# A change to a kernel

A Trainium2 kernel in raw Bass. Each change is traced through the code before it is run; then its result is given, and at the end why.

## The inputs

The reference program's inputs, by name, type and shape:

~~~text
x: float32 [8, 128, 128]
ctx_1024: float32 [8, 128, 128]
L0_attn_in_proj_w: float32 [512, 128]
L0_attn_conv_w: float32 [256, 1, 4]
L0_attn_conv_bias: float32 [256]
L0_attn_x_proj_w: float32 [40, 256]
L0_attn_dt_proj_w: float32 [256, 8]
L0_attn_dt_proj_bias: float32 [256]
L0_attn_A_log: float32 [256, 16]
L0_attn_D_skip: float32 [256]
L0_attn_convb_w: float32 [256, 1, 4]
L0_attn_convb_bias: float32 [256]
L0_attn_x_proj_b_w: float32 [40, 256]
L0_attn_dt_proj_b_w: float32 [256, 8]
L0_attn_dt_proj_b_bias: float32 [256]
L0_attn_A_b_log: float32 [256, 16]
L0_attn_D_b_skip: float32 [256]
L0_attn_out_proj_w: float32 [128, 256]
L0_xattn_Wq: float32 [128, 128]
L0_xattn_Wk: float32 [128, 128]
L0_xattn_Wv: float32 [128, 128]
L0_xattn_Wo: float32 [128, 128]
L0_ffn_gate_w: float32 [128, 8]
L0_ffn_w1: float32 [8, 128, 512]
L0_ffn_w2: float32 [8, 512, 128]
~~~

## The kernel

This version passes the check below. Parts that the changes do not touch are left out, as marked.

~~~python
from contextlib import ExitStack
import concourse.bass as bass
from concourse import mybir
F32 = mybir.dt.float32
BF16 = mybir.dt.bfloat16
U32 = mybir.dt.uint32
ALU = mybir.AluOpType
ACT = mybir.ActivationFunctionType
AX = mybir.AxisListType
P = 128
BANK = 512
EPS = 1e-5
def decoder_layer_kernel(nc, x, ctx_1024, in_proj_w, conv_w, conv_bias, x_proj_w, dt_proj_w, dt_proj_bias,
                         A_log, D_skip, convb_w, convb_bias, x_proj_b_w, dt_proj_b_w, dt_proj_b_bias,
                         A_b_log, D_b_skip, out_proj_w, Wq, Wk, Wv, Wo, gate_w, w1, w2, out):
    B, S, D = x.shape
    T = B * S
    TH = T // 2
    HB = B // 2
    DI = in_proj_w.shape[0] // 2
    NH = DI // P
    N = A_log.shape[1]
    R = dt_proj_w.shape[1]
    K = conv_w.shape[2]
    PAD = K - 1
    SP = S + 2 * PAD
    B3, C0, DT0 = 3 * N, 64, 96
    XM = DT0 + R
    VB = 6
    HEADS = 16
    DH = D // HEADS
    GH = 4
    CH = 8
    LAST = 2 * B + 6
    ROUTE0 = 2 * B + 3
    E = gate_w.shape[1]
    F = w1.shape[2]
    FC = F // P
    CAP = 160
    HC = CAP // 2
    SLOTS = E * CAP
    ST = SLOTS // P
    SCALE = float(DH) ** -0.5
    assert S == P and D == P and TH == BANK and NH == 2 and CH * S == 2 * BANK
    d_slots = nc.dram_tensor("dispatched_tokens", (SLOTS + T, D), F32).ap()
    d_expert = nc.dram_tensor("expert_outputs", (SLOTS + P, D), F32).ap()
    with ExitStack() as ctx:
        def sb(name, shape, dt=F32):
            return ctx.enter_context(nc.sbuf_tensor(name, shape, dt))
        def sem(name):
            return ctx.enter_context(nc.semaphore(name))
        bank = ctx.enter_context(nc.psum_tensor("bank", [P, 8, BANK], F32))
        ident = sb("ident", [P, P])
        x_tok = sb("x_tok", [P, B, D])
        ctx_tok = sb("ctx_tok", [P, B, D])
# ... lines 56 to 72 left out
        winT = sb("winT", [P, 2 * NH, P])
        woutT = sb("woutT", [P, NH, D])
        xprojT = sb("xprojT", [P, 2, NH, XM])
        dtT = sb("dtT", [P, 2, NH, P])
        qkvT = sb("qkvT", [P, 3, D])
        woT = sb("woT", [P, HEADS // GH, D])
        diag_d = sb("diag_d", [P, 2, NH, P])
        sel = sb("sel", [B3, N, P], BF16)
        uT = sb("uT", [P, 2, NH, T])
        szT = sb("szT", [P, NH, T])
        sel_id = sb("sel_id", [B3, N])
        parts = sb("parts", [B3, 2, T], BF16)
        rows = sb("rows", [P, T])
        c_col = sb("c_col", [P, 2, B, N])
        acc = sb("acc", [P, VB, DI])
        y_part = wkT[:, :, :, :].rearrange("p a k d -> p a (k d)")
        soft_t = sb("soft_t", [P, T])
        delta = sb("delta", [P, 2, NH, T])
        du = uT
        arena = sb("arena", [P, 12, T])
        head_mask = sb("head_mask", [P, GH])
        k_maskT = sb("k_maskT", [P, B, GH, S])
        k_flat = k_maskT[:, :, :, :].rearrange("p b j k -> p (b j k)")
        v_pad = delta[:, :, :, :].rearrange("p a h t -> p (a h t)").rearrange("p (b h e) -> p b h e", b=B, h=HEADS)
        x1 = x_tok
        x2 = ctx_tok
        stats = sb("stats", [P, B, 6])
        moments = sb("moments", [P, B, 2])
        rstd = sb("rstd", [P, B])
        neg_half = sb("neg_half", [P, B])
        soft_buf = k_flat.rearrange("p (c t) -> p c t", t=T)
        soft = [[(soft_buf[:, 2 * h, :], soft_buf[:, 2 * h + 1, :], arena[:, 8 + h, :]) for h in range(NH)],
                [(soft_buf[:, 2 * h, :], soft_buf[:, 2 * h + 1, :], soft_buf[:, 2 * h, :]) for h in range(NH)]]
        soft_rest = [[soft_t[:, :], arena[:, 10, :]], [soft_t[:, :], soft_t[:, :]]]
        rmax = sb("rmax", [P, 2, CH])
        rsum = sb("rsum", [P, 2, CH])
        route = sb("route", [P, 3, B, E])
        route_b = sb("route_b", [P, 8, B])
        zeros = sb("zeros", [P, D])
        tri = sb("tri", [P, P], BF16)
        ones = sb("ones", [P, P], BF16)
        route_mask_bf = sb("route_mask_bf", [P, B, E], BF16)
        rev_e = sb("rev_e", [P, B, E])
        dump = sb("dump", [P, B])
        slot_u = sb("slot_u", [P, B], U32)
        take_u = sb("take_u", [P, B], U32)
        wk = arena[:, 8, :].rearrange("p (a k d) -> p a k d", a=2, k=K)
        u_pre = delta[:, 1, :, :]
        xi = k_flat[:, 0:B * SP].rearrange("p (b s) -> p b s", b=B)
        ctxT = arena[:, 10, :]
        dA = [[arena[:, 2 * (g % 2) + h, :] for h in range(NH)] for g in range(2)]
        dBx = [[arena[:, 4 + 2 * (g % 2) + h, :] for h in range(NH)] for g in range(2)]
        hs = [[arena[:, 8 + 2 * (g % 2) + h, :] for h in range(NH)] for g in range(2)]
        wo_pad = arena[:, 11, 0:BANK].rearrange("p (h e) -> p h e", h=HEADS)
        rests = soft_t[0:2 * N, :]
        y_rest = arena[:, 0, 0:BANK]
        yzT = uT[:, 0, :, :]
        res1 = arena[:, 8, :].rearrange("p (b d) -> p b d", b=B)
        x1T = arena[:, 9, :]
        qT = arena[:, 10, :]
        prob = [arena[:, c, :].rearrange("p (h k) -> p h k", h=CH) for c in range(3)]
        probT = [arena[:, 3 + c, :].rearrange("p (h k) -> p h k", h=CH) for c in range(2)]
        outT = [arena[:, 6, BANK * c:BANK * c + BANK] for c in range(2)]
        res2 = arena[:, 8, :].rearrange("p (b d) -> p b d", b=B)
        x2T = arena[:, 9, :]
        xe = arena[:, 0:2, :].rearrange("p a t -> p (a t)")[:, 0:SLOTS].rearrange("p (j d) -> p j d", j=ST)
        xeT = arena[:, 2:4, :].rearrange("p a t -> p (a t)")[:, 0:SLOTS]
        eoT = [arena[:, 9, CAP * k:CAP * k + CAP] for k in range(2)]
        hid = [arena[:, 4 + e, 0:FC * CAP].rearrange("p (c s) -> p c s", c=FC) for e in range(2)]
        eo = arena[:, 6:8, :].rearrange("p a (e s d) -> p (a e) s d", s=2, d=D)
        back = arena[:, 10, :].rearrange("p (b d) -> p b d", b=B)
        res3 = arena[:, 8, :].rearrange("p (b d) -> p b d", b=B)
        y_out = arena[:, 11, :].rearrange("p (b d) -> p b d", b=B)
        mamba_in = [(conv_w, conv_bias, x_proj_w, dt_proj_w, dt_proj_bias, A_log, D_skip),
                    (convb_w, convb_bias, x_proj_b_w, dt_proj_b_w, dt_proj_b_bias, A_b_log, D_b_skip)]
        def col(vec, h):
            return vec_cols[:, NH * vec + h:NH * vec + h + 1]
        x_in, win_in, small_in, wout_in = sem("x_in"), sem("win_in"), sem("small_in"), sem("wout_in")
        conv_w_in, small_gp_in = sem("conv_w_in"), sem("small_gp_in")
        ctx_in, attn_w_in, moe_w_in = sem("ctx_in"), sem("attn_w_in"), sem("moe_w_in")
        full = [sem(f"bank{i}_full") for i in range(8)]
        read = [sem(f"bank{i}_read") for i in range(8)]
        dve, act, pool = sem("dve_steps"), sem("act_steps"), sem("pool_steps")
        ident_ok, consts_ok, dtw_ok, pads_ok = sem("ident_ok"), sem("consts_ok"), sem("dtw_ok"), sem("pads_ok")
        wk_ok, diag_ok, sel_ok, head_mask_ok = sem("wk_ok"), sem("diag_ok"), sem("sel_ok"), sem("head_mask_ok")
        dt_rows_ok, parts_ok, a_exp, a_ok = sem("dt_rows_ok"), sem("parts_ok"), sem("a_exp"), sem("a_ok")
        rest_added, sel_id_ok = sem("rest_added"), sem("sel_id_ok")
        xpad_ok, conv_ok, silu_ok, e_used = sem("xproj_pad_ok"), sem("conv_ok"), sem("silu_ok"), sem("e_used")
        soft_in, delta_ok, du_ok = sem("softplus_terms"), sem("delta_ok"), sem("du_ok")
        b_bc, b_sb = sem("b_broadcast"), sem("b_in_sbuf")
        u_used = sem("u_used")
        dA_ok, dBx_ok, scanned = sem("dA_ok"), sem("dBx_ok"), sem("scanned")
        turned, acc_ok, part_ok, added = sem("turned"), sem("acc_ok"), sem("y_part_ok"), sem("added")
        var_ok, rstd_ok, x1_ok, x2_ok = sem("var_ok"), sem("rstd_ok"), sem("x1_ok"), sem("x2_ok")
        exp_ok, sums_ok, prob_ok = sem("exp_ok"), sem("sums_ok"), sem("prob_ok")
        av_half = sem("av_half")
        wo_pad_ok, v_zero = sem("wo_pad_ok"), sem("v_zero")
        gate_d, gate_exp, route_mask = sem("gate_shifted"), sem("gate_exp"), sem("route_mask")
        slots_ok, zero_ok, dispatched = sem("slots_ok"), sem("zero_ok"), sem("dispatched")
        xe_in = [sem(f"xe_in{k}") for k in range(2)]
        take_ok, eo_out, y_ok, stored = sem("take_ok"), sem("eo_out"), sem("y_ok"), sem("stored")
        gathered = [sem(f"gathered_pair{k}") for k in range(B // 2)]
        plan = [("xT0", 0), ("xT1", 1), ("winT", 2), ("wkT0", 3)]
        plan += [("xi0", 0), ("xi1", 1), ("xproj", 6), ("u0_0", 4), ("u0_1", 5), ("dtw", 7), ("wkT1", 0), ("woutT", 1)]
        plan += [("x0_0", 2), ("x0_1", 3), ("qkv", 6), ("z00", 0), ("z01", 1), ("z10", 7), ("z11", 4), ("woT", 5)]
        plan += [("c0", 4)]
        plan += [(f"d0{h}{th}", 2 * h + th) for h in range(NH) for th in range(2)]
        plan += [("skip0_0", 7), ("skip0_1", 4), ("skip0_2", 5), ("y_rest", 6), ("u1_0", 2), ("u1_1", 3)]
        scan_from = len(plan)
        plan += [("x1_0", 7), ("x1_1", 7)]
        plan += [(f"d1{h}{th}", 7) for h in range(NH) for th in range(2)]
        plan += [("c1", 7), ("skip1_0", 7), ("skip1_1", 7), ("skip1_2", 7)]
        plan += [(f"yT{h}{th}", 2 * th + h) for th in range(2) for h in range(NH)]
        plan += [("ctxT0", 6), ("ctxT1", 7)]
        plan += [("o0", 4), ("o1", 5), ("k0", 0), ("v0", 1), ("k1", 2), ("v1", 3)]
        plan += [("x1T0", 6), ("q0", 4), ("x1T1", 7), ("s0", 0, 2), ("q1", 5), ("s1", 2, 2)]
        for i in range(LAST):
            if 1 <= i < 2 * B - 1:
# ... lines 191 to 201 left out
        for e in range(E + 2):
            plan += [(f"h{e}", 2 * (e % 2), 2)] if e < E else []
            plan += [(f"eoT{e - 1}", 4 + (e - 1) % 2)] if 1 <= e <= E else []
            plan += [(f"eo{e - 2}", 6 + e % 2)] if e >= 2 else []
        where, before, holder, uses = {}, {}, [None] * 8, [0] * 8
        for n, (name, i, *width) in enumerate(plan):
            if n == scan_from:
                held_at_scan, holder = holder[0:6], [None] * 6 + holder[6:8]
            banks = range(i, i + (width or [1])[0])
            where[name] = (i, uses[i])
            before[name] = sorted({holder[k] for k in banks} - {None})
            uses[i] += 1
            for k in banks:
                holder[k] = name
        def wait_read(eng, name):
            i, n = where[name]
            eng.wait_ge(read[i], n + 1)
        def to_fill(pe, name):
            for old in before[name]:
                wait_read(pe, old)
            return bank[:, where[name][0], :]
        def filled(name, last):
            last.then_inc(full[where[name][0]], 1)
        def to_read(eng, name):
            i, n = where[name]
            eng.wait_ge(full[i], n + 1)
            return bank[:, i, :]
        def was_read(name, last):
            last.then_inc(read[where[name][0]], 1)
        ROWS_AT, C_AT, D_AT, SKIP_AT = (0, 2), 8, (4, 5, 6, 7), (9, 10, 11)
        EXP_AT, REST_AT, ADD_AT, LN_AT, DELTA_AT, DU_AT = (7, 9), (8, 10), (9, 11), 11, (12, 13), (13, 14)
        def half(th):
            return slice(TH * th, TH * th + TH)
        def group(g):
            return slice(HB * g, HB * g + HB)
        def tiles(ap, n):
            return ap.rearrange("p (a c) -> p a c", a=n)
        def split_rests(eng, link, dr, th):
            cols = half(th)
            link(eng.tensor_copy(parts[0:2 * N, dr, cols], rests[:, cols]))
            link(eng.tensor_tensor(rests[0:N, cols], rests[0:N, cols], parts[0:N, dr, cols], ALU.subtract))
            eng.tensor_copy(parts[0:N, dr, cols], rests[0:N, cols]).then_inc(parts_ok, 1)
# ... lines 244 to 283 left out
        def _(gp):
            steps = [0]
            def link(ins):
                steps[0] += 1
                ins.then_inc(pool, 1)
                gp.wait_ge(pool, steps[0])
# ... lines 290 to 304 left out
            gp.wait_ge(attn_w_in, 64)
            gp.tensor_copy(wo_pad[:, :, 0:DH], wqkvo[:, 3, :].rearrange("p (h e) -> p h e", h=HEADS)).then_inc(wo_pad_ok, 1)
            gp.memset(zeros[:, :], 0.0).then_inc(consts_ok, 1)
            gp.memset(neg_half[:, :], -0.5).then_inc(consts_ok, 1)
# ... lines 309 to 312 left out
            gp.iota(rev_e[:, :, :], pattern=[[0, B], [-1, E]], base=E, channel_multiplier=0,
                    allow_small_or_imprecise_dtypes=True).then_inc(consts_ok, 1)
            gp.iota(dump[:, :], pattern=[[S, B]], base=SLOTS, channel_multiplier=1,
                    allow_small_or_imprecise_dtypes=True).then_inc(consts_ok, 1)
            wait_read(gp, "xproj")
            for dr in range(2):
# ... lines 319 to 326 left out
            def add_rest(dr, h):
                gp.wait_ge(e_used, NH * dr + h + 1)
                relu = soft[dr][h][1]
                if dr == 0:
                    for th in range(2):
                        wait_read(gp, f"d0{h}{th}")
                gp.tensor_tensor(relu, relu, soft_rest[dr][h], ALU.add).then_inc(rest_added, 1)
            add_rest(0, 0)
            def dbx_step(g, slot, dr, restarts=False):
                gp.wait_ge(b_sb, g + 1)
                for h in range(NH):
                    if isinstance(g, int) and g == 0:
                        gp.wait_ge(du_ok, h + 1)
                    if not isinstance(g, int) or g >= 2:
                        gp.wait_ge(scanned, NH * (g - 2) + h + 1)
                    if restarts:
                        edge = (S - 1) * dr
                        link(gp.memset(tiles(dA[slot][h], B)[:, :, edge:edge + 1], 0.0))
                    gp.tensor_tensor(dBx[slot][h], du[:, dr, h, :], b_row[:, slot, :], ALU.mult).then_inc(dBx_ok, 1)
            for g in range(N):
                dbx_step(g, g % 2, 0, restarts=g < 2)
# ... lines 348 to 350 left out
                if g in DELTA_AT:
# ... lines 352 to 354 left out
                    gp.wait_ge(rest_added, 1 + h + 1)
                    gp.tensor_tensor(delta[:, 1, h, :], relu, ln, ALU.add).then_inc(delta_ok, 1)
            gp.wait_ge(du_ok, 2 * NH)
            for j in range(2):
# ... lines 359 to 362 left out
            def rstd_of(norm, g):
                gp.wait_ge(var_ok, B * norm + HB * g + HB)
                link(gp.tensor_scalar(rstd[:, group(g)], moments[:, group(g), 1], EPS, None, ALU.add))
                gp.tensor_tensor(rstd[:, group(g)], rstd[:, group(g)], neg_half[:, group(g)],
                                 ALU.pow).then_inc(rstd_ok, 1)
            def rstds(norm):
                for g in range(2):
                    rstd_of(norm, g)
            gp.wait_ge(dA_ok, NH * 2 * N)
            gp.memset(v_pad[:, :, :, DH:32], 0.0).then_inc(v_zero, 1)
            rstds(0)
            for i in range(2 * B):
                gp.wait_ge(sums_ok, i + 1)
                gp.tensor_tensor(prob[i % 3], prob[i % 3], rsum[:, i % 2, :].unsqueeze(2).to_broadcast([P, CH, S]),
                                 ALU.mult).then_inc(prob_ok, 1)
            rstds(1)
            gp.wait_ge(zero_ok, 32)
            for g in range(2):
                gp.wait_ge(slots_ok, g + 1)
                for b in range(HB * g, HB * g + HB):
                    gp.indirect_dma_start(d_slots, bass.IndirectOffsetOnAxis(slot_u[:, b:b + 1], 0),
                                          x2[:, b, :], None).then_inc(dispatched, 16)
            gp.wait_ge(take_ok, 2)
            gp.wait_ge(eo_out, 16 * (E // 2))
# ... lines 387 to 391 left out
        def _(sc):
            def evacuate(name, dst, rearranged=lambda ap: ap, func=ACT.Copy, **how):
                was_read(name, sc.activation(dst, rearranged(to_read(sc, name)), func, **how))
            evacuate("xT1", xT[:, group(1), PAD:PAD + S], lambda ap: tiles(ap, HB))
# ... lines 396 to 399 left out
            def silu_u(dr):
                for th in range(2):
                    evacuate(f"u{dr}_{th}", uT[:, dr, 0, half(th)], func=ACT.Silu, bias=col(dr, 0))
                sc.wait_ge(conv_ok, dr + 1)
                sc.activation(uT[:, dr, 1, :], u_pre[:, dr, :], ACT.Silu, bias=col(dr, 1)).then_inc(silu_ok, 1)
            wait_read(sc, "xproj")
            silu_u(0)
            evacuate("dtw", dtT[DT0:XM, :, :, :].rearrange("p a h e -> p (a h) e"),
                     lambda ap: tiles(ap, 2 * NH)[DT0:XM, :, :])
            def copy_rows(dr, th):
                sc.activation(rows[C0:XM, half(th)], to_read(sc, f"x{dr}_{th}")[C0:XM, :],
                              ACT.Copy).then_inc(dt_rows_ok, 1)
            def copy_c(dr):
                evacuate(f"c{dr}", c_col[:, dr, :, :], lambda ap: tiles(ap[:, 0:B * N], B))
            def absolute(dr, h, th):
                sc.activation(soft[dr][h][0][:, half(th)], to_read(sc, f"d{dr}{h}{th}"), ACT.Abs,
                              bias=col(2 + dr, h)).then_inc(act, 1)
            def exp_abs(dr, h):
                e = soft[dr][h][0]
                sc.wait_ge(act, 2 * NH * dr + 2 * h + 2)
                sc.activation(e, e, ACT.Exp, scale=-1.0).then_inc(soft_in, 1)
            def log_one_plus(dr, h):
                e, _, ln = soft[dr][h]
                sc.wait_ge(soft_in, 2 * NH * dr + NH)
                if dr:
                    sc.wait_ge(e_used, NH * dr + h + 1)
                sc.activation(ln, e, ACT.Ln, bias=1.0).then_inc(soft_in, 1)
# ... lines 427 to 444 left out
            def y_parts(g, n, slot, dr):
                sc.wait_ge(turned, 4 * g + 4)
                if not isinstance(g, int) or g >= 2:
                    sc.wait_ge(added, g - 1)
                for b in range(VB, B):
                    at = DI * (b - VB)
                    last = sc.activation(y_part[:, slot, at:at + DI], bank[:, 5, at:at + DI], ACT.Copy,
                                         scale=c_col[:, dr, b, bass.ds(n, 1)])
                last.then_inc(part_ok, 1)
            def scan_step(g, n, slot, dr):
                sc.wait_ge(b_bc, g + 1)
                if not isinstance(g, int) or g >= 2:
                    sc.wait_ge(dBx_ok, NH * (g - 1))
                sc.activation(b_row[:, slot, :], bank[:, 0:2, :].rearrange("p a t -> p (a t)"),
                              ACT.Copy).then_inc(b_sb, 1)
                inner = slice(1 - dr, S - dr)
                for h in range(NH):
                    if isinstance(g, int) and g == 0:
# ... lines 463 to 465 left out
                    sc.activation(tiles(dA[slot][h], B)[:, :, inner], tiles(delta[:, dr, h, :], B)[:, :, inner],
                                  ACT.Exp, scale=a_neg[:, dr, h, bass.ds(n, 1)]).then_inc(dA_ok, 1)
            sc.wait_ge(a_ok, 1)
            wait_read(sc, "c0")
            for pair in range(VB // 2):
                evacuate(f"skip0_{pair}", acc[:, 2 * pair:2 * pair + 2, :], lambda ap: tiles(ap, 2))
            for g in range(N):
# ... lines 473 to 481 left out
                if g - 2 in D_AT:
                    h, th = D_AT.index(g - 2) // 2, D_AT.index(g - 2) % 2
                    absolute(1, h, th)
                    evacuate(f"d1{h}{th}", soft[1][h][1][:, half(th)], func=ACT.Relu, bias=col(3, h))
                if g in EXP_AT:
                    exp_abs(1, EXP_AT.index(g))
                if g == LN_AT:
                    for h in range(NH):
                        log_one_plus(1, h)
            sc.wait_ge(delta_ok, 2 * NH)
            for j in range(2):
                scan_step(N + j, j, j, 1)
                y_parts(N + j - 2, N + j - 2, j, 0)
            with sc.Fori(1, N // 2, 1) as i:
                for j in range(2):
                    scan_step(N + 2 * i + j, 2 * i + j, j, 1)
                    y_parts(N + 2 * i + j - 2, 2 * i + j - 2, j, 1)
            for j in range(2):
                y_parts(2 * N - 2 + j, N - 2 + j, j, 1)
            evacuate("y_rest", y_rest)
            for g in range(2):
                evacuate(f"ctxT{g}", ctxT[:, half(g)])
            for g in range(2):
                sc.wait_ge(head_mask_ok, 1)
                src = tiles(to_read(sc, f"k{g}"), HB)
                for j in range(GH):
                    last = sc.activation(k_maskT[:, group(g), j, :], src, ACT.Copy, scale=head_mask[:, j:j + 1])
                was_read(f"k{g}", last)
                evacuate(f"v{g}", v_pad[:, group(g), :, 0:DH].rearrange("p b h e -> p (b h) e"),
                         lambda ap: tiles(ap, HB * HEADS))
            evacuate("x1T1", x1T[:, half(1)])
            evacuate("q1", qT[:, half(1)])
            def route_exp(g):
                sc.wait_ge(gate_d, g + 1)
                sc.activation(route[:, 1, group(g), :], route[:, 0, group(g), :], ACT.Exp).then_inc(gate_exp, 1)
            for i in range(LAST):
                if i < 2 * B:
                    wait_read(sc, f"s{i}")
                    sc.activation(prob[i % 3], prob[i % 3], ACT.Exp, scale=SCALE).then_inc(exp_ok, 1)
                if 2 <= i < 2 * B + 2:
                    c = i - 2
                    to_read(sc, f"pT{c}")
                    if c >= 2:
                        if c % 2:
                            to_read(sc, f"av{c // 2 - 1}")
                        else:
                            sc.wait_ge(av_half, c // 2)
                    was_read(f"pT{c}", sc.activation(probT[c % 2].rearrange("p h k -> p (h k)"),
                                                     bank[:, 4:6, :].rearrange("p a t -> p (a t)"), ACT.Copy))
                if i % 2 == 0 and 4 <= i < 2 * B + 4:
                    b = i // 2 - 2
                    if b >= 2:
                        to_read(sc, f"wo{b - 2}")
                    evacuate(f"av{b}", outT[b % 2])
                if i == ROUTE0 + 1:
                    route_exp(0)
            evacuate("x2T1", x2T[:, half(1)])
            route_exp(1)
            evacuate("xeT0", xeT[:, 0:BANK])
            evacuate("xeT2", xeT[:, 2 * BANK:SLOTS], lambda ap: ap[:, 0:SLOTS - 2 * BANK])
            for e in range(E):
                to_read(sc, f"h{e}")
                if e >= 2:
                    to_read(sc, f"eoT{e - 2}")
                i = where[f"h{e}"][0]
                was_read(f"h{e}", sc.activation(
                    hid[e % 2], bank[:, i:i + 2, :].rearrange("p a (c s) -> p (a c) s", c=2)[:, :, 0:CAP], ACT.Relu))
        @block.tensor
        def _(pe):
            def turn(dst, src):
                return pe.transpose(dst, src, ident[0:src.shape[0], 0:src.shape[0]])
            def turn_group(name, sources):
                dst = to_fill(pe, name)
                for n, src in enumerate(sources):
                    last = turn(dst[0:src.shape[1], src.shape[0] * n:src.shape[0] * (n + 1)], src)
                filled(name, last)
            pe.wait_ge(ident_ok, 1)
# ... lines 559 to 569 left out
            def project_in(name, c, th):
                dst = to_fill(pe, name)
                filled(name, pe.matmul(dst, winT[:, c, :], xT[:, group(th), PAD:PAD + S], start=True, stop=True))
            for th in range(2):
                project_in(f"xi{th}", 1, th)
            def conv(dr):
                wait_read(pe, f"wkT{dr}")
                for th in range(2):
                    dst = to_fill(pe, f"u{dr}_{th}")
                    for k in range(K):
                        off = k if dr == 0 else 2 * PAD - k
                        last = pe.matmul(dst, wkT[:, dr, k, :], xT[:, group(th), off:off + S],
                                         start=(k == 0), stop=(k == K - 1))
                    filled(f"u{dr}_{th}", last)
            pe.wait_ge(small_in, 16 * 8)
            dst = to_fill(pe, "xproj")
            RX = R + 2 * N
# ... lines 587 to 597 left out
            def project_rows(dr, th):
                wait_read(pe, f"u{dr}_{th}")
                pe.wait_ge(silu_ok, dr + 1)
                dst = to_fill(pe, f"x{dr}_{th}")
                for h in range(NH):
                    last = pe.matmul(dst[0:XM, :], xprojT[:, dr, h, :], uT[:, dr, h, half(th)],
                                     start=(h == 0), stop=(h == NH - 1))
                filled(f"x{dr}_{th}", last)
            def turn_c(dr):
                pe.wait_ge(dt_rows_ok, 2 * dr + 2)
                dst = to_fill(pe, f"c{dr}")
                for b in range(B):
                    last = pe.transpose(dst[:, N * b:N * b + N], rows[C0:C0 + N, S * b:S * b + S],
                                        ident[C0:C0 + N, C0:C0 + N])
                filled(f"c{dr}", last)
            def project_delta(dr, h, th):
                pe.wait_ge(dt_rows_ok, 2 * dr + th + 1)
                dst = to_fill(pe, f"d{dr}{h}{th}")
                filled(f"d{dr}{h}{th}", pe.matmul(dst, dtT[DT0:XM, dr, h, :], rows[DT0:XM, half(th)],
                                                  start=True, stop=True))
# ... lines 618 to 649 left out
            def to_all(dr, n, done):
                for th in range(2):
                    last = pe.matmul(bank[:, th, :], sel[:, bass.ds(n, 1), :].rearrange("p a m -> p (a m)"),
                                     parts[:, dr, half(th)], start=True, stop=True)
                last.then_inc(done, 1)
            def add_part(g, slot):
                pe.wait_ge(part_ok, g + 1)
                return pe.matmul(bank[:, 6, :], ident[:, :], y_part[:, slot, :], start=False, stop=False,
                                 skip_group_check=True)
# ... lines 659 to 708 left out
            for j in range(2):
                scan_step(2 * N - 2 + j, j, None)
            add_part(2 * N - 2, 0)
            filled("y_rest", add_part(2 * N - 1, 1))
# ... lines 713 to 715 left out
            for th in range(2):
                if th:
                    wait_read(pe, "y_rest")
                for h in range(NH):
                    sources = [acc[:, b, P * h:P * h + P] if b < VB else
                               y_rest[:, DI * (b - VB) + P * h:DI * (b - VB) + P * h + P]
                               for b in range(HB * th, HB * th + HB)]
# ... lines 723 to 737 left out
            def turn_x1(g):
                pe.wait_ge(x1_ok, HB * (g + 1))
                turn_group(f"x1T{g}", [x1[:, b, :] for b in range(HB * g, HB * g + HB)])
            def queries(g):
                wait_read(pe, f"x1T{g}")
                dst = to_fill(pe, f"q{g}")
                filled(f"q{g}", pe.matmul(dst, qkvT[:, 0, :], x1T[:, half(g)], start=True, stop=True))
            for g in range(2):
                wait_read(pe, f"ctxT{g}")
                dst = to_fill(pe, f"k{g}")
                filled(f"k{g}", pe.matmul(dst, qkvT[:, 1, :], ctxT[:, half(g)], start=True, stop=True))
                dst = to_fill(pe, f"v{g}")
                for b in range(HB):
                    t0 = TH * g + S * b
                    last = pe.matmul(dst[:, D * b:D * b + D], ctxT[:, t0:t0 + S], qkvT[:, 2, :],
                                     start=True, stop=True)
                filled(f"v{g}", last)
            def scores(i):
                b, c = i // 2, i % 2
                to_fill(pe, f"s{i}")
                wait_read(pe, f"k{b // HB}")
                wait_read(pe, f"q{b // HB}")
                for g in (2 * c, 2 * c + 1):
                    rows = slice(32 * g, 32 * g + 32)
                    last = pe.matmul(bank[:, g, :], qT[rows, S * b:S * b + S],
                                     k_maskT[rows, b, :, :].rearrange("p j k -> p (j k)"), start=True, stop=True)
                filled(f"s{i}", last)
            def turn_probs(i):
                pe.wait_ge(prob_ok, i + 1)
                to_fill(pe, f"pT{i}")
                for h in range(CH):
                    last = turn(bank[:, 4 + h // 4, S * (h % 4):S * (h % 4) + S], prob[i % 3][:, h, :])
                filled(f"pT{i}", last)
            def weigh_values(i):
                b, c = i // 2, i % 2
                wait_read(pe, f"v{b // HB}")
                wait_read(pe, f"pT{i}")
                dst = bank[:, where[f"av{b}"][0], :] if c else to_fill(pe, f"av{b}")
                for h in range(CH * c, CH * c + CH):
                    g, j = h // GH, h % GH
                    last = pe.matmul(dst[32 * j:32 * j + 32, S * g:S * g + S], v_pad[:, b, h, :],
                                     probT[c][:, h % CH, :], start=True, stop=True)
                if not c:
                    last.then_inc(av_half, 1)
                else:
                    filled(f"av{b}", last)
            def gate_logits(g):
                pe.wait_ge(x2_ok, HB * (g + 1))
                turn_group(f"x2T{g}", [x2[:, b, :] for b in range(HB * g, HB * g + HB)])
                pe.wait_ge(moe_w_in, 48)
                dst = to_fill(pe, f"logits{g}")
                wait_read(pe, f"x2T{g}")
                for b in range(HB):
                    t0 = TH * g + S * b
                    last = pe.matmul(dst[:, E * b:E * b + E], x2T[:, t0:t0 + S], gate[:, :], start=True, stop=True)
                filled(f"logits{g}", last)
            def count_tokens(g):
# ... lines 795 to 798 left out
                first = HB * g
                pe.matmul(dst[:, 0:HB * E], tri[:, :], masks[:, E * first:E * (first + HB)], start=True, stop=False,
                          skip_group_check=True)
                for ago in range(1, first + HB):
                    skipped = max(ago - first, 0)
                    last = pe.matmul(dst[:, E * skipped:E * HB], ones[:, :],
                                     masks[:, E * (first + skipped - ago):E * (first + HB - ago)],
                                     start=False, stop=(ago == first + HB - 1), skip_group_check=True)
                filled(f"count{g}", last)
            pe.wait_ge(v_zero, 1)
# ... lines 809 to 862 left out
        def _(ve):
            steps = [0]
            def link(ins):
                steps[0] += 1
                ins.then_inc(dve, 1)
                ve.wait_ge(dve, steps[0])
            def evacuate(name, dst, rearranged=lambda ap: ap):
                was_read(name, ve.tensor_copy(dst, rearranged(to_read(ve, name))))
            ve.wait_ge(win_in, 16)
            ve.wait_ge(conv_w_in, 32)
            for dr in range(2):
                for k in range(K):
                    ve.tensor_scalar(wk[:, dr, k, :], win[:, 0, :], cw[:, dr, 0, k:k + 1], None,
                                     ALU.mult).then_inc(wk_ok, 1)
                if dr == 0:
                    evacuate("xT0", xT[:, group(0), PAD:PAD + S], lambda ap: tiles(ap, HB))
            def conv(dr):
                pre = tiles(u_pre[:, dr, :], B)
                for k in range(K):
                    off = k if dr == 0 else 2 * PAD - k
                    src, tap = xi[:, :, off:off + S], cw[:, dr, 1, k:k + 1]
                    if k == 0:
                        link(ve.tensor_scalar(pre, src, tap, None, ALU.mult))
                    else:
                        last = ve.scalar_tensor_tensor(pre, src, tap, pre, ALU.mult, ALU.add)
                        if k < K - 1:
                            link(last)
                last.then_inc(conv_ok, 1)
            for th in range(2):
                wait_read(ve, f"xi{th}")
            ve.wait_ge(pads_ok, 4)
            conv(0)
            src = to_read(ve, "xproj")
            by_j = src[:, 0:(R + 2 * N) * 2 * NH].rearrange("p (j m) -> p j m", j=2 * NH)
            xp_j = xprojT[:, :, :, :].rearrange("p a h m -> p (a h) m")
            ve.wait_ge(xpad_ok, 1)
            for r in range(3):
                ve.tensor_copy(xp_j[:, :, N * r:N * r + N], by_j[:, :, R:R + N])
            ve.tensor_copy(xp_j[:, :, C0:C0 + N], by_j[:, :, R + N:R + 2 * N])
            ve.tensor_copy(xp_j[:, :, DT0:XM], by_j[:, :, 0:R])
            was_read("xproj", ve.tensor_copy(vec_cols[:, :], src[:, 256:256 + 6 * NH]))
            evacuate("wkT1", wkT[:, 1, :, :], lambda ap: tiles(ap, K))
            evacuate("woutT", woutT[:, :, :], lambda ap: tiles(ap[:, 0:NH * P], NH))
            wait_read(ve, "xproj")
            ve.tensor_reduce(sel_id[:, :], ident[0:B3, 0:B3].rearrange("p (r n) -> p n r", r=3), AX.X,
                             ALU.add).then_inc(sel_id_ok, 1)
            ve.tensor_reduce(head_mask[:, :], ident[:, :].rearrange("p (g j i) -> p j g i", g=4, j=GH),
                             AX.XY, ALU.add).then_inc(head_mask_ok, 1)
            conv(1)
            def split_rows(dr, th):
                cols = half(th)
                src = to_read(ve, f"x{dr}_{th}")
                link(ve.tensor_copy(parts[:, dr, cols], src[0:B3, :]))
                ve.wait_ge(dt_rows_ok, 2 * dr + th + 1)
                was_read(f"x{dr}_{th}", ve.tensor_tensor(rests[:, cols], src[0:2 * N, :],
                                                         parts[0:2 * N, dr, cols], ALU.subtract))
                if dr:
                    wait_read(ve, f"x{dr}_{th}")
                    split_rests(ve, link, dr, th)
            def log1p_rest(dr, h):
                ve.wait_ge(parts_ok, 2 * dr + 2)
                e, rest = soft[dr][h][0], soft_rest[dr][h]
                ve.wait_ge(soft_in, 2 * NH * dr + h + 1)
                link(ve.tensor_scalar(rest, e, 1.0, -1.0, ALU.add, ALU.add))
                ve.tensor_tensor(rest, e, rest, ALU.subtract).then_inc(e_used, 1)
            def weigh_u(dr, h):
                ve.wait_ge(delta_ok, NH * dr + h + 1)
                ve.wait_ge(u_used, dr + 1)
                ve.tensor_tensor(du[:, dr, h, :], delta[:, dr, h, :], uT[:, dr, h, :], ALU.mult).then_inc(du_ok, 1)
            for th in range(2):
                split_rows(0, th)
            for h in range(NH):
                for th in range(2):
                    src = to_read(ve, f"d0{h}{th}")
                    ve.wait_ge(act, 2 * h + th + 1)
                    was_read(f"d0{h}{th}", ve.tensor_scalar(soft[0][h][1][:, half(th)], src, col(2, h), 0.0,
                                                            ALU.add, ALU.max))
            ve.wait_ge(a_exp, 1)
            ve.tensor_scalar(a_neg[:, :, :, :], a_neg[:, :, :, :], -1.0, None, ALU.mult).then_inc(a_ok, 1)
            for h in range(NH):
                log1p_rest(0, h)
            ve.wait_ge(e_used, NH)
            relu = soft[0][1][1]
            link(ve.tensor_tensor(relu, relu, soft_rest[0][1], ALU.add))
            for h in range(NH):
                _, relu, ln = soft[0][h]
                ve.wait_ge(soft_in, NH + h + 1)
                if h == 0:
                    ve.wait_ge(rest_added, 1)
                ve.tensor_tensor(delta[:, 0, h, :], relu, ln, ALU.add).then_inc(delta_ok, 1)
                weigh_u(0, h)
            def scan_step(g, slot, dr):
                for h in range(NH):
                    ve.wait_ge(dA_ok, NH * g + h + 1)
                    ve.wait_ge(dBx_ok, NH * g + h + 1)
                    if not isinstance(g, int) or g >= 2:
                        ve.wait_ge(turned, 4 * (g - 1))
                    o, a, v = hs[slot][h], dA[slot][h], dBx[slot][h]
                    if dr:
                        o, a, v = o[:, ::-1], a[:, ::-1], v[:, ::-1]
                    ve.tensor_tensor_scan(o, a, v, 0.0, ALU.mult, ALU.add).then_inc(scanned, 1)
            def sum_y(g, n, dr):
                for b in range(VB):
                    ve.wait_ge(turned, 4 * g + b // 2 + 1)
                    if isinstance(g, int) and g == 0:
                        wait_read(ve, f"skip0_{b // 2}")
                    else:
                        ve.wait_ge(acc_ok, VB * (g - 1) + b + 1)
                    at = DI * (b % 2)
                    ve.scalar_tensor_tensor(acc[:, b, :], bank[:, 2 + b // 2, at:at + DI],
                                            c_col[:, dr, b, bass.ds(n, 1)], acc[:, b, :],
                                            ALU.mult, ALU.add).then_inc(acc_ok, 1)
            wait_read(ve, "c0")
            for g in range(N):
# ... lines 977 to 981 left out
                if g - 1 in SKIP_AT:
                    k = SKIP_AT.index(g - 1)
                    src = tiles(to_read(ve, f"skip1_{k}"), 2)
                    ve.wait_ge(acc_ok, VB * g)
                    pair = acc[:, 2 * k:2 * k + 2, :]
                    was_read(f"skip1_{k}", ve.tensor_tensor(pair, src, pair, ALU.add))
                    wait_read(ve, f"skip1_{k}")
                if g in REST_AT:
# ... lines 990 to 1004 left out
            for th in range(2):
                for h in range(NH):
                    wait_read(ve, f"z{h}{th}")
                    src = to_read(ve, f"yT{h}{th}")
                    was_read(f"yT{h}{th}", ve.tensor_tensor(yzT[:, h, half(th)], src, szT[:, h, half(th)], ALU.mult))
            def moments_of(res, b):
                link(ve.bn_stats(stats[:, b, :], res[:, b, :]))
                ve.bn_aggr(moments[:, b, :], stats[:, b, :]).then_inc(var_ok, 1)
            def normalize(res, dst, norm, g, done):
                ve.wait_ge(rstd_ok, 2 * norm + g + 1)
                for b in range(HB * g, HB * g + HB):
                    ve.tensor_scalar(dst[:, b, :], res[:, b, :], moments[:, b, 0:1], rstd[:, b:b + 1],
                                     ALU.subtract, ALU.mult).then_inc(done, 1)
            for g in range(2):
                src = tiles(to_read(ve, f"o{g}"), HB)
                was_read(f"o{g}", ve.tensor_tensor(res1[:, group(g), :], src, x_tok[:, group(g), :], ALU.add))
                wait_read(ve, f"o{g}")
                for b in range(HB * g, HB * g + HB):
                    moments_of(res1, b)
            normalize(res1, x1, 0, 0, x1_ok)
            evacuate("x1T0", x1T[:, half(0)])
            normalize(res1, x1, 0, 1, x1_ok)
            evacuate("q0", qT[:, half(0)])
            def shift_scores(i):
                c = i % 2
                to_read(ve, f"s{i}")
                src = bank[:, 2 * c:2 * c + 2, :].rearrange("p a (j k) -> p (a j) k", j=GH)
                if i >= 3:
                    to_read(ve, f"pT{i - 3}")
                if i >= 2:
                    wait_read(ve, f"s{i - 2}")
                link(ve.tensor_reduce(rmax[:, c, :], src, AX.X, ALU.max))
                was_read(f"s{i}", ve.tensor_tensor(prob[i % 3], src, rmax[:, c, :].unsqueeze(2).to_broadcast([P, CH, S]),
                                                   ALU.subtract))
            def sum_exps(i):
                ve.wait_ge(exp_ok, i + 1)
                if i >= 2:
                    ve.wait_ge(prob_ok, i - 1)
                link(ve.tensor_reduce(rsum[:, i % 2, :], prob[i % 3], AX.X, ALU.add))
                ve.reciprocal(rsum[:, i % 2, :], rsum[:, i % 2, :]).then_inc(sums_ok, 1)
            def over_e(ap):
                return ap.unsqueeze(2).to_broadcast([P, HB, E])
            def choose_expert(g):
                bs = group(g)
                top, chosen = (route_b[:, k, bs] for k in (0, 1))
                shifted, scratch = route[:, 0, bs, :], route[:, 2, bs, :]
                logits = tiles(to_read(ve, f"logits{g}")[:, 0:HB * E], HB)
                link(ve.tensor_reduce(top, logits, AX.X, ALU.max))
                ve.tensor_tensor(shifted, logits, over_e(top), ALU.subtract).then_inc(gate_d, 1)
                was_read(f"logits{g}", ve.tensor_tensor(scratch, logits, over_e(top), ALU.is_ge))
                wait_read(ve, f"logits{g}")
                link(ve.tensor_tensor(scratch, scratch, rev_e[:, bs, :], ALU.mult))
                link(ve.tensor_reduce(chosen, scratch, AX.X, ALU.max))
                ve.tensor_tensor(route_mask_bf[:, bs, :], rev_e[:, bs, :], over_e(chosen),
                                 ALU.is_equal).then_inc(route_mask, 1)
            def place_tokens(g):
# ... lines 1061 to 1063 left out
                ve.wait_ge(route_mask, g + 1)
                counts = tiles(to_read(ve, f"count{g}")[:, 0:HB * E], HB)
                was_read(f"count{g}", ve.tensor_tensor(scratch, counts, route_mask_bf[:, bs, :], ALU.mult))
                wait_read(ve, f"count{g}")
                link(ve.tensor_reduce(place, scratch, AX.X, ALU.add))
                ve.tensor_scalar(fits, place, float(CAP), None, ALU.is_le)
                link(ve.scalar_tensor_tensor(slot, chosen, -float(CAP), place, ALU.mult, ALU.add))
                link(ve.tensor_scalar(take, slot, float(CAP * E - 1 - SLOTS), None, ALU.add))
                link(ve.scalar_tensor_tensor(slot, slot, float(CAP * E - 1), dump[:, bs], ALU.add, ALU.subtract))
                link(ve.tensor_tensor(slot, slot, fits, ALU.mult))
                ve.tensor_tensor(slot_u[:, bs], slot, dump[:, bs], ALU.add).then_inc(slots_ok, 1)
                link(ve.tensor_tensor(take, take, fits, ALU.mult))
                ve.tensor_scalar(take_u[:, bs], take, float(SLOTS), None, ALU.add).then_inc(take_ok, 1)
                ve.wait_ge(gate_exp, g + 1)
                link(ve.tensor_reduce(total, e_exp, AX.X, ALU.add))
                link(ve.reciprocal(p_top, total))
                link(ve.tensor_tensor(p_top, p_top, fits, ALU.mult))
            for i in range(LAST + 1):
                if i < 2 * B:
# ... lines 1083 to 1085 left out
                if i % 2 == 0 and 6 <= i < 2 * B + 6:
                    b = i // 2 - 3
                    src = to_read(ve, f"wo{b}")
                    was_read(f"wo{b}", ve.tensor_tensor(res2[:, b, :], src[:, 0:D], x1[:, b, :], ALU.add))
                    wait_read(ve, f"wo{b}")
# ... lines 1091 to 1116 left out
_INS = ["x", "ctx_1024", "L0_attn_in_proj_w", "L0_attn_conv_w", "L0_attn_conv_bias", "L0_attn_x_proj_w",
# ... lines 1118 to 1121 left out
def kernel(**inputs):
# ... lines 1123 to 1128 left out
    for name in _INS:
        a = _np.ascontiguousarray(inputs[name])
        arrays[f"in_{name}"] = a
        args.append(nc.dram_tensor(f"in_{name}", a.shape, _mybir.dt.from_np(a.dtype), kind="ExternalInput").ap())
    shape = inputs["x"].shape
    args.append(nc.dram_tensor("out_0", shape, _mybir.dt.from_np(_np.dtype("float32")), kind="ExternalOutput").ap())
# ... lines 1135 to 1138 left out
~~~

## The check

Each version is built for the chip and then run in the instruction-level simulator with its race detector on. The run must end, and the outputs must be finite and agree with the reference within bounds. A version can fail by a data race, a semaphore race, a deadlock, NaN or inf, wrong values, a read of memory that it has not written, or a refusal by the build. The simulator fills memory that was never written with NaN and refuses most reads of bytes that still belong to an earlier tile.

## Change 1, to the kernel above

~~~diff
--- before.py
+++ after.py
@@ -91,6 +91,7 @@
         du = uT
         arena = sb("arena", [P, 12, T])
         head_mask = sb("head_mask", [P, GH])
+        group_mask = sb("group_mask", [P, HEADS // GH])
         k_maskT = sb("k_maskT", [P, B, GH, S])
         k_flat = k_maskT[:, :, :, :].rearrange("p b j k -> p (b j k)")
         v_pad = delta[:, :, :, :].rearrange("p a h t -> p (a h t)").rearrange("p (b h e) -> p b h e", b=B, h=HEADS)
@@ -129,7 +130,7 @@
         yzT = uT[:, 0, :, :]
         res1 = arena[:, 8, :].rearrange("p (b d) -> p b d", b=B)
         x1T = arena[:, 9, :]
-        qT = arena[:, 10, :]
+        q_maskT = uT[:, :, :, :].rearrange("p a h t -> p (a h) t")
         prob = [arena[:, c, :].rearrange("p (h k) -> p h k", h=CH) for c in range(3)]
         probT = [arena[:, 3 + c, :].rearrange("p (h k) -> p h k", h=CH) for c in range(2)]
         outT = [arena[:, 6, BANK * c:BANK * c + BANK] for c in range(2)]
@@ -164,6 +165,7 @@
         dA_ok, dBx_ok, scanned = sem("dA_ok"), sem("dBx_ok"), sem("scanned")
         turned, acc_ok, part_ok, added = sem("turned"), sem("acc_ok"), sem("y_part_ok"), sem("added")
         var_ok, rstd_ok, x1_ok, x2_ok = sem("var_ok"), sem("rstd_ok"), sem("x1_ok"), sem("x2_ok")
+        q_first_ok = sem("q_first_ok")
         exp_ok, sums_ok, prob_ok = sem("exp_ok"), sem("sums_ok"), sem("prob_ok")
         av_half = sem("av_half")
         wo_pad_ok, v_zero = sem("wo_pad_ok"), sem("v_zero")
@@ -502,15 +504,23 @@
             for g in range(2):
                 evacuate(f"ctxT{g}", ctxT[:, half(g)])
             for g in range(2):
-                sc.wait_ge(head_mask_ok, 1)
+                sc.wait_ge(head_mask_ok, 2)
                 src = tiles(to_read(sc, f"k{g}"), HB)
                 for j in range(GH):
                     last = sc.activation(k_maskT[:, group(g), j, :], src, ACT.Copy, scale=head_mask[:, j:j + 1])
                 was_read(f"k{g}", last)
                 evacuate(f"v{g}", v_pad[:, group(g), :, 0:DH].rearrange("p b h e -> p (b h) e"),
                          lambda ap: tiles(ap, HB * HEADS))
+            def mask_queries(half_tokens, groups):
+                src = to_read(sc, f"q{half_tokens}")
+                for g in groups:
+                    last = sc.activation(q_maskT[:, g, half(half_tokens)], src, ACT.Copy,
+                                         scale=group_mask[:, g:g + 1])
+                was_read(f"q{half_tokens}", last)
+            sc.wait_ge(q_first_ok, 1)
+            mask_queries(0, (2, 3))
             evacuate("x1T1", x1T[:, half(1)])
-            evacuate("q1", qT[:, half(1)])
+            mask_queries(1, range(HEADS // GH))
             def route_exp(g):
                 sc.wait_ge(gate_d, g + 1)
                 sc.activation(route[:, 1, group(g), :], route[:, 0, group(g), :], ACT.Exp).then_inc(gate_exp, 1)
@@ -756,11 +766,13 @@
                 b, c = i // 2, i % 2
                 to_fill(pe, f"s{i}")
                 wait_read(pe, f"k{b // HB}")
-                wait_read(pe, f"q{b // HB}")
+                if i:
+                    wait_read(pe, f"q{b // HB}")
+                else:
+                    pe.wait_ge(q_first_ok, 1)
                 for g in (2 * c, 2 * c + 1):
-                    rows = slice(32 * g, 32 * g + 32)
-                    last = pe.matmul(bank[:, g, :], qT[rows, S * b:S * b + S],
-                                     k_maskT[rows, b, :, :].rearrange("p j k -> p (j k)"), start=True, stop=True)
+                    last = pe.matmul(bank[:, g, :], q_maskT[:, g, S * b:S * b + S],
+                                     k_maskT[:, b, :, :].rearrange("p j k -> p (j k)"), start=True, stop=True)
                 filled(f"s{i}", last)
             def turn_probs(i):
                 pe.wait_ge(prob_ok, i + 1)
@@ -908,6 +920,9 @@
                              ALU.add).then_inc(sel_id_ok, 1)
             ve.tensor_reduce(head_mask[:, :], ident[:, :].rearrange("p (g j i) -> p j g i", g=4, j=GH),
                              AX.XY, ALU.add).then_inc(head_mask_ok, 1)
+            ve.tensor_reduce(group_mask[:, :], ident[:, :].rearrange("p (g r) -> p g r", r=GH * DH),
+                             AX.X, ALU.add).then_inc(head_mask_ok, 1)
+            ve.wait_ge(head_mask_ok, 2)
             conv(1)
             def split_rows(dr, th):
                 cols = half(th)
@@ -1024,7 +1039,10 @@
             normalize(res1, x1, 0, 0, x1_ok)
             evacuate("x1T0", x1T[:, half(0)])
             normalize(res1, x1, 0, 1, x1_ok)
-            evacuate("q0", qT[:, half(0)])
+            src = to_read(ve, "q0")
+            for g in range(2):
+                last = ve.tensor_scalar(q_maskT[:, g, half(0)], src, group_mask[:, g:g + 1], None, ALU.mult)
+            last.then_inc(q_first_ok, 1)
             def shift_scores(i):
                 c = i % 2
                 to_read(ve, f"s{i}")
~~~

### Trace

1. The hunks in order.
- `group_mask` is a new SBUF tensor [P, 4], fp32, 16 bytes per partition.
- `qT` (arena slot 10) goes. `q_maskT` is a view of `uT`, [P, 4, T].
- `q_first_ok` is a new semaphore.
- ScalarE: the wait on `head_mask_ok` rises from 1 to 2. `mask_queries(0, (2, 3))` is added before the `x1T1` evacuation, and `mask_queries(1, range(4))` replaces the `q1` evacuation.
- TensorE `scores`: i = 0 waits on `q_first_ok`, the others on `read` of q. The operands now have 128 rows instead of 32.
- VectorE: a second reduce writes `group_mask`, and a wait for 2 follows.
- VectorE: the `q0` evacuation becomes two `tensor_scalar` into groups 0 and 1 with no `was_read`.

2. Shapes. `TH == BANK` gives T = 1024, S = 128, B = 8, HB = 4. D = 128 and HEADS = 16 give DH = 8, and GH = 4. The reduce views `ident` as "p (g r)" with r = 32, so g = 4. Reducing X leaves [P, 4], which matches the tile. Entry (p, g) is 1 when 32g <= p < 32g+32, else 0. The output is fp32, so no low-precision accumulation arises. `HEADS // GH` = 4 equals the number of slices in `q_maskT`, since "p (a h) t" gives 2·2 = 4.

3. Are the scores the same product? Before: rows 32g..32g+31 of q against the same rows of `k_maskT`. After: `q_maskT[:, g, S * b:S * b + S]` has zero outside those rows, and `k_maskT[:, b, :, :]` has all 128 rows written by the four activations with `scale=head_mask`. Could a zero meet a NaN? Every row of both operands is written from a finite PSUM bank, since the k projection fills all 128 partitions. The extra rows add 0. The output is 128 × 512 fp32, exactly one bank, g = 0, 1 for s0 and 2, 3 for s1. Both operands start at partition 0. The value holds.

4. Who writes `group_mask` before its readers? VectorE writes it with `.then_inc(head_mask_ok, 1)`, second after `head_mask`. Both increments come from one engine, so value 2 needs both. ScalarE reads it after `sc.wait_ge(head_mask_ok, 2)`. VectorE reads it after its own `ve.wait_ge(head_mask_ok, 2)`, which answers the warning that a same-engine scalar operand may be read stale. No printed wait still asks for 1. The wait cannot hang: its producers stand immediately before it on the same queue. `ident` is read as the neighbouring reduce reads it, after `wait_read(ve, "xproj")`; xproj was filled by TensorE after `pe.wait_ge(ident_ok, 1)`, so the order reaches VectorE.

5. Does VectorE overwrite live bytes of `uT`? Groups 0 and 1, half 0, are `uT[:, 0, :, 0:512]`, which is `yzT` half 0. Its reader is the output projection on TensorE that fills o0 and o1. VectorE has read `to_read(ve, "o0")` and "o1" before `normalize`, and only then reaches q0. The matmul for o0 has completed by `full[4]`, o1 by `full[5]`. The body of the projection is left out, but the pair (fill, full) must cover its reads. VectorE's own writes to `yzT` are older on the same queue and were read across TensorE already. Clear.

6. ScalarE's first write: groups 2 and 3, half 0, lie in `uT[:, 1, :, :]`, which is `du` of direction 1. Its readers are `dbx_step` on GpSimd, u1 projections, the skip matmuls and VectorE's in-place `weigh_u(1, h)`. The last `dBx` increment precedes the last scan, that precedes the `turned` transposes, and ScalarE's `y_parts` waits for `turned` of the last g. Then `evacuate("y_rest", y_rest)` stands ahead on this queue. The skip1 banks were read by VectorE during the first scan. VectorE's `weigh_u(1, h)` writes du before the second scan, signalled by `du_ok`, which GpSimd awaits at `2 * NH`. Ordered.

7. ScalarE's second write: groups 0 to 3, half 1. Groups 0 and 1 are `yzT` half 1, read for o1. `mask_queries(1, ...)` starts with `to_read(sc, "q1")`. TensorE fills q1 after `wait_read(pe, "x1T1")`, which needs `x1_ok` of 8, hence VectorE past o1. During ScalarE's first write TensorE may run scores(0), reading groups 0, 1, columns 0 to 127. ScalarE writes groups 2, 3 at half 0 and everything at columns 512 to 1023: disjoint bytes.

8. scores by hand. i = 0: b = 0, c = 0, reads groups 0 and 1, columns 0..127. The wait is `q_first_ok` 1, carried by the second VectorE op. VectorE is strict FIFO, so group 0 precedes group 1. i = 1: c = 1, groups 2, 3; `wait_read(pe, "q0")` means ScalarE's group 3 op, the `last`, whose group 2 op is ahead in its FIFO. i = 2: groups 0, 1 of b = 1, same wait, and TensorE already held `q_first_ok`. i = 8: b = 4, waits q1, columns 512..639, all four groups written. i = 15: columns 896..1023. No unwritten read.

9. PSUM bank 4 now has two readers of q0. VectorE's two ops end before `q_first_ok`; ScalarE waits `sc.wait_ge(q_first_ok, 1)` before reading. No pair overlaps in the bank. The next filling is pT0 on banks 4 and 5 at its first `to_fill`, which waits for reads of q0 and q1, both now from ScalarE after VectorE's read. TensorE's s0 goes to banks 0 and 1; ScalarE released k0 and v0 earlier. No collision.

10. Does `read[4]` keep its count? o0 is incremented by VectorE, q0 once by ScalarE's `was_read`; pT0 next. Can a wait for o0 be met by q0's increment? q0's increment follows `q_first_ok`, which follows VectorE's `wait_read(ve, "o0")` on that queue, and TensorE waited for o0 before filling q0. Unambiguous. `full[4]` for q0 cannot be passed by pT0, since pT0 waits for ScalarE's read.

11. Deadlock? VectorE needs q0 full: TensorE needs x1T0 read, by VectorE earlier. ScalarE needs `q_first_ok`, then x1T1 full, which TensorE fills after `x1_ok` 8, issued by VectorE before q0. s0 needs only `q_first_ok` plus k0. q1 needs x1T1 read by ScalarE; s1 needs q0 read, ahead of that on ScalarE. Whichever printed-plan order is followed, no cycle closes. The TensorE driver lines are left out.

12. Removed waits. VectorE's `was_read` on q0 formerly let s0 start; `q_first_ok` carries the same VectorE history, so shift_scores(0) writing `prob[0]` loses no edge. Arena slot 10, no longer rewritten by q, keeps `ctxT` until `back`; the later gathers depend on much later work. Other aliases of `uT` are only `du` and `yzT`, neither used after o1.

13. Operand rules: `tensor_scalar` takes one PSUM tensor and an SBUF [P, 1] scalar, fp32 out to SBUF. `activation` from PSUM with a [P, 1] scale is legal. `group_mask` holds 16 bytes per partition, and the total cannot be formed from the printed lines.

14. Weighing: no fault was found. The riskiest new access is the reuse of `uT` under `q_maskT` while `yzT` was live; VectorE's reads of o0 and o1 ahead of q0, and `to_read(sc, "q1")` for ScalarE, close it. The split read of bank 4 is closed by `sc.wait_ge(q_first_ok, 1)`. The forecast is a pass, with the unseen TensorE lines as the remaining doubt.

Verdict before the run: it passes the check (chance of passing: 90 in 100).

### Result

The version passed the check.

## Why change 1 passed

A near version failed with a data race:

~~~text
PsumBankConflict: PSUM bank conflict (core 0): Activation READ(bank) and the earlier DVE READ(bank) both use PSUM bank 4, partitions 0-31, and nothing orders them: the earlier instruction is DVE instruction #354 and engine Activation is only synchronized with DVE instructions through #348.
[cut]
~~~

From that version to this one:

~~~diff
--- before.py
+++ after.py
@@ -518,4 +518,5 @@
                                          scale=group_mask[:, g:g + 1])
                 was_read(f"q{half_tokens}", last)
+            sc.wait_ge(q_first_ok, 1)
             mask_queries(0, (2, 3))
             evacuate("x1T1", x1T[:, half(1)])
~~~

The easiest place to break is q0 in PSUM bank 4, which now has two readers. VectorE reads it for groups 0 and 1 with `ve.tensor_scalar(q_maskT[:, g, half(0)], src, ...)`. ScalarE reads it for groups 2 and 3 in `mask_queries(0, (2, 3))`.

Both wait on the same `full` semaphore through `to_read`, so that wait alone lets them start together. The added `sc.wait_ge(q_first_ok, 1)` makes ScalarE wait for the increment on VectorE's second operation, and VectorE is strict FIFO.

The near version differs only by lacking that line. Its message names an Activation READ and an earlier DVE READ of bank 4, partitions 0-31, with Activation synchronized only through DVE #348 while the reader is #354. The message counts two unordered reads as a conflict. The Trainium skill's PSUM page says the same of the chip: ScalarE and VectorE reads in one bank and quadrant collide.

The line also makes ScalarE's single `was_read` a sound release of the bank for both readers. On the SBUF side, scores(0) reads only groups 0 and 1 and waits for `q_first_ok`; every later call waits for `was_read` on q0 or q1. VectorE passes `to_read(ve, "o0")` and "o1" before it overwrites `yzT` half 0.

The trace in hindsight. The forecast was right. Step 9 decided it: it found the two readers of q0 in bank 4 and the wait that parts them, the pair the near version's message names. Step 11 is false in one detail: s0 does not need only `q_first_ok` plus k0, because `to_fill(pe, "s0")` covers banks 0 and 1 and so also waits for the read of v0. ScalarE releases v0 ahead of its own wait on `q_first_ok`, as step 9 notes, so no cycle comes of it. Steps 5 and 7 rest on the left-out body of the output projection, step 11 on the left-out TensorE driver lines, and steps 9 and 10 on the unprinted plan entry of pT0. The pass settles, for the simulator, the doubts about reusing `uT`, about the order of the driver lines and about a cycle among `q_first_ok`, x1T1 and s0. It settles nothing about a run on the chip.

To carry over. When one engine's evacuation of a PSUM bank is split between ScalarE and VectorE, check that the bank's release follows both reads and, where the two reads share a quadrant, that a semaphore orders them; a shared wait for the fill orders neither against the other.
